# A change to a kernel

A Trainium2 kernel in Tile. Each change is traced through the code before it is run; then its result is given, and at the end why.

## The kernel

This version passes the check below.

~~~python
from contextlib import ExitStack
import concourse.bass as bass
import concourse.tile as tile
from concourse import mybir
from concourse.bass import ds, ts
from concourse._compat import with_exitstack
F32 = mybir.dt.float32
F16 = mybir.dt.float16
BF = mybir.dt.bfloat16
I32 = mybir.dt.int32
U16 = mybir.dt.uint16
AF = mybir.ActivationFunctionType
ALU = mybir.AluOpType
AX = mybir.AxisListType
QMID = 32.0
SUMS = 2.0**-13
LARGEST = 4.0
LEAST = 2.0**-100
EXPONENT = 0x7F800000
@with_exitstack
def adaln_ffn(ctx: ExitStack, tc: tile.TileContext, x, cond, cw, qw, ws, wz, bias, out):
    nc = tc.nc
    B, C, T = x.shape
    _, NK, D = cw.shape
    N = qw.shape[2]
    P = 128
    NP = B // 2
    NG = NP // 2
    KT = T // P
    LO, HI = slice(0, C), slice(C, P)
    WARM = 36
    WARM_2 = 50
    xf = x.rearrange("(i j) c t -> (j c) i t", j=2)
    of = out.rearrange("(i j) c t -> (j c) i t", j=2)
    const = ctx.enter_context(tc.tile_pool(name="const", bufs=1))
    xp = ctx.enter_context(tc.tile_pool(name="xp", bufs=6))
    ap = ctx.enter_context(tc.tile_pool(name="ap", bufs=2))
    hp = ctx.enter_context(tc.tile_pool(name="hp", bufs=2))
    sp = ctx.enter_context(tc.tile_pool(name="sp", bufs=4))
    qp = ctx.enter_context(tc.tile_pool(name="qp", bufs=3))
    ps_h = ctx.enter_context(tc.tile_pool(name="ps_h", bufs=1, space=bass.MemoryType.PSUM))
    ps_o = ctx.enter_context(tc.tile_pool(name="ps_o", bufs=2, space=bass.MemoryType.PSUM))
    ps_s = ctx.enter_context(tc.tile_pool(name="ps_s", bufs=2, space=bass.MemoryType.PSUM))
    ctx.enter_context(tc.manual_schedule())
    ctx.enter_context(nc.allow_low_precision("bounds of magnitudes alone"))
    xts = {}
    def load_pair(p):
        g, i = divmod(p, 2)
        if i == 0:
            xts[g] = xp.tile([P, 2, T], F32, name="xt")
        nc.sync.dma_start(xts[g][:, i, :], xf[:, p, :])
    def load_x(g):
        xts[g] = xp.tile([P, 2, T], F32, name="xt")
        nc.sync.dma_start(xts[g], xf[:, 2 * g : 2 * g + 2, :])
    NW = qw.shape[1] // P
    qrs = {}
    def load_q(w):
        qrs[w] = qp.tile([P, N], U16, name="qr", bufs=NW)
        nc.sync.dma_start(qrs[w], qw[0, ts(w, P), :])
    w32 = const.tile([P, NK, D], F32, name="w32")
    cb = const.tile([P, B], I32, name="cb")
    zsb = const.tile([P, N], F32, name="zsb")
    scb = const.tile([P, N], F32, name="scb")
    bib = const.tile([P, N], F32, name="bib")
    nc.scalar.dma_start(w32[LO], cw)
    nc.sync.dma_start(w32[HI], cw)
    load_pair(0)
    load_q(0)
    load_q(1)
    nc.sync.dma_start(cb, cond.partition_broadcast(P))
    load_pair(1)
    load_q(2)
    load_q(3)
    one = const.tile([P, 2], F32, name="one")
    nc.vector.memset(one, 0.0)
    nc.scalar.activation(one, one, AF.Copy, bias=1.0)
    ones = const.tile([P, P], BF, name="ones")
    nc.gpsimd.memset(ones, 0.0)
    for h in (LO, HI):
        nc.gpsimd.memset(ones[h, h], SUMS)
    spread = const.tile([NK, P], F32, name="spread")
    nc.gpsimd.memset(spread, LARGEST)
    off = const.tile([P, P], I32, name="off")
    nc.gpsimd.iota(off, pattern=[[1, P]], base=0, channel_multiplier=-1)
    eye = const.tile([P, P], F32, name="eye")
    nc.vector.tensor_scalar(eye, off, 0, None, ALU.is_equal)
    kio = const.tile([P, NK], I32, name="kio")
    nc.gpsimd.iota(kio, pattern=[[1, NK]], base=0, channel_multiplier=0)
    def powers(sums, up, down, pool):
        at_least = pool.tile([P, sums.shape[1]], F32, name="at_least")
        nc.vector.tensor_scalar(at_least, sums, LEAST, None, ALU.max)
        nc.vector.tensor_scalar(
            down.bitcast(I32), at_least.bitcast(I32), EXPONENT, EXPONENT, ALU.bitwise_and, ALU.bitwise_xor
        )
        nc.vector.tensor_scalar(up.bitcast(I32), at_least.bitcast(I32), EXPONENT, None, ALU.bitwise_and)
    qT = const.tile([P, KT, N], F16, name="qT")
    qis = {}
    def unpack(kt):
        qis[kt] = qp.tile([P, N], U16, name="qi")
        if kt in (2, 3):
            nc.vector.tensor_scalar(qis[kt], qrs[kt - 2], 6, 63, ALU.logical_shift_right, ALU.bitwise_and)
        else:
            nc.vector.tensor_scalar(qis[kt], qrs[kt if kt < 2 else kt - 2], 63, None, ALU.bitwise_and)
    def centre(kt, eng):
        if eng is nc.scalar:
            nc.scalar.activation(qT[:, kt, :], qis[kt], AF.Copy, bias=-QMID)
        else:
            eng.tensor_scalar(qT[:, kt, :], qis[kt], 1.0, -QMID, ALU.mult, ALU.add)
    tab = const.tile([P, NK, 2, D], F16, name="tab")
    wup = const.tile([P, NK], F32, name="wup")
    wdn = const.tile([P, NK], F32, name="wdn")
    wsc = const.tile([P, NK, D], F32, name="wsc")
    wmx = const.tile([P, NK], F32, name="wmx")
    tmp = {}
    def weights_largest():
        nc.vector.tensor_reduce(wmx, w32, AX.X, ALU.max, apply_absolute_value=True)
    def weights_turn():
        pt = ps_s.tile([NK, P], F32, name="pt", tag="s")
        nc.tensor.matmul(pt, lhsT=wmx, rhs=eye, start=True, stop=True)
        tmp["pt"] = pt
    def weights_diagonal():
        most = const.tile([NK, 1], F32, name="most")
        nc.vector.tensor_reduce(most, tmp["pt"], AX.X, ALU.max)
        diag = const.tile([NK, NK], F32, name="diag")
        nc.vector.tensor_scalar(diag, eye[0:NK, 0:NK], most[:, 0:1], None, ALU.mult)
        tmp["diag"] = diag
    def weights_bounds():
        pw = ps_s.tile([P, NK], F32, name="pw", tag="s")
        nc.tensor.matmul(pw, lhsT=spread, rhs=tmp["diag"], start=True, stop=True)
        tmp["pw"] = pw
    def weights_powers():
        powers(tmp["pw"], wup, wdn, const)
    def weights_scaled():
        nc.vector.tensor_tensor(wsc, w32, wdn.unsqueeze(2).to_broadcast([P, NK, D]), ALU.mult)
    def weights_high():
        nc.scalar.copy(tab[:, :, 0, :], wsc)
    def weights_low():
        nc.vector.tensor_tensor(tab[:, :, 1, :], wsc, tab[:, :, 0, :], ALU.subtract)
    cp = const.tile([P, NP], I32, name="cp")
    wupb = const.tile([P, NP], F32, name="wupb")
    hot = const.tile([P, NP, NK], F32, name="hot")
    def weights_of_pairs():
        cbv = cb.rearrange("p (i j) -> p i j", j=2)
        for j, h in enumerate((LO, HI)):
            nc.vector.tensor_copy(cp[h], cbv[h, :, j])
        nc.vector.tensor_tensor(
            hot, cp.unsqueeze(2).to_broadcast([P, NP, NK]), kio.unsqueeze(1).to_broadcast([P, NP, NK]), ALU.is_equal
        )
        nc.vector.tensor_tensor(hot, hot, wup.unsqueeze(1).to_broadcast([P, NP, NK]), ALU.mult)
        nc.vector.tensor_reduce(wupb, hot, AX.X, ALU.add)
    wsts = {}
    def select(g):
        for p in (2 * g, 2 * g + 1):
            wst = sp.tile([P, 2, 2, D], F16, name="wst")
            for j in range(2):
                k = nc.gpsimd.value_load(cb[0:1, 2 * p + j : 2 * p + j + 1], min_val=0, max_val=NK - 1)
                nc.gpsimd.tensor_copy(wst[:, :, j, :], tab[:, ds(k, 1), :, :].rearrange("p o a d -> p (o a) d"))
            wsts[p] = wst
    st = {}
    BOTH = slice(0, 2)
    def magnitudes(g, i):
        if i == 0:
            st[g] = {
                "l1": sp.tile([P, 2], BF, name="l1"),
                "xs": sp.tile([P, 2], F32, name="xs"),
                "up": sp.tile([P, 2], F32, name="up"),
                "down": sp.tile([P, 2], F32, name="down"),
                "hf": ap.tile([P, 2, T], F16, name="hf"),
                "lf": ap.tile([P, 2, T], F16, name="lf"),
                "xa": ap.tile([P, 2, 2, T], F16, name="xa"),
            }
        junk = ap.tile([P, T], BF, name="junk", bufs=1)
        nc.scalar.activation(junk, xts[g][:, i, :], AF.Abs, accum_out=st[g]["l1"][:, i : i + 1])
    def bounds(g, sl=BOTH):
        pl = ps_s.tile([P, 2], F32, name="pl", tag="s")
        nc.tensor.matmul(pl[:, sl], lhsT=ones, rhs=st[g]["l1"][:, sl], start=True, stop=True)
        st[g]["pl"] = pl
    def scales(g, sl=BOTH):
        powers(st[g]["pl"][:, sl], st[g]["up"][:, sl], st[g]["down"][:, sl], sp)
    def unscales(g):
        st[g]["u"] = sp.tile([P, 2], F32, name="u")
        nc.vector.scalar_tensor_tensor(
            st[g]["u"], st[g]["up"], 0.25, wupb[:, 2 * g : 2 * g + 2], ALU.mult, ALU.mult
        )
    ALL = slice(0, T)
    HALVES = [slice(0, T // 2), slice(T // 2, T)]
    def split_1(g, i, ts_=ALL, sums=None):
        nc.scalar.activation(
            st[g]["hf"][:, i, ts_],
            xts[g][:, i, ts_],
            AF.Copy,
            scale=st[g]["down"][:, i : i + 1],
            accum_out=st[g]["xs"][:, i : i + 1] if sums is None else sums,
        )
    def split_2(g, i, ts_=ALL):
        nc.vector.scalar_tensor_tensor(
            st[g]["lf"][:, i, ts_],
            xts[g][:, i, ts_],
            st[g]["down"][:, i : i + 1],
            st[g]["hf"][:, i, ts_],
            ALU.mult,
            ALU.subtract,
        )
    def stack_high(g, sl=BOTH, ts_=ALL):
        hf, xa = st[g]["hf"], st[g]["xa"]
        nc.sync.dma_start(xa[LO, sl, 0, ts_], hf[LO, sl, ts_])
        nc.sync.dma_start(xa[HI, sl, 1, ts_], hf[HI, sl, ts_])
    def stack_low(g, sl=BOTH, ts_=ALL):
        lf, xa = st[g]["lf"], st[g]["xa"]
        nc.sync.dma_start(xa[HI, sl, 0, ts_], lf[LO, sl, ts_])
        nc.sync.dma_start(xa[LO, sl, 1, ts_], lf[HI, sl, ts_])
    def split_sums(g):
        xs = st[g]["xs"]
        xh = sp.tile([P, 2, 2], F16, name="xh")
        for j, (h, o) in enumerate(((LO, HI), (HI, LO))):
            nc.scalar.copy(xh[h, :, j], xs[h, :])
            for i in range(2):
                s = slice(i, i + 1)
                nc.scalar.activation(xh[o, s, j], xh[h, s, j], AF.Identity, bias=xs[h, s], scale=-1.0)
        st[g]["xh"] = xh
    def feature_sums(g):
        xh = st[g]["xh"]
        pu = ps_s.tile([P, 2, 2], F32, name="pu", tag="s")
        for i in range(2):
            for a in range(2):
                nc.tensor.matmul(
                    pu[:, i, :],
                    lhsT=wsts[2 * g + i][:, a].rearrange("p j d -> p (j d)"),
                    rhs=xh[:, i, :],
                    start=(a == 0),
                    stop=(a == 1),
                )
        st[g]["pu"] = pu
    def unscale_sums(g):
        hs = sp.tile([P, 2], F32, name="hs")
        for j, h in enumerate((LO, HI)):
            nc.vector.tensor_tensor(hs[h, :], st[g]["pu"][h, :, j], st[g]["u"][h, :], ALU.mult)
        st[g]["hs"] = hs
    hs_pair = {}
    def stage1(p):
        g, i = divmod(p, 2)
        ph = ps_h.tile([P, KT, 2, D], F32, name="ph")
        for kt in range(KT):
            for j in range(2):
                for a in range(2):
                    nc.tensor.matmul(
                        ph[:, kt, j, :],
                        lhsT=st[g]["xa"][:, i, j, ts(kt, P)],
                        rhs=wsts[p][:, a, j, :],
                        start=(a == 0),
                        stop=(a == 1),
                    )
        return ph.rearrange("p k j d -> p k (j d)")
    def stage1_high(p, ph, kts=slice(0, KT)):
        if p not in hs_pair:
            hs_pair[p] = [hp.tile([P, KT, P], F16, name="hh"), hp.tile([P, KT, P], F16, name="hl")]
        nc.scalar.copy(hs_pair[p][0][:, kts, :], ph[:, kts, :])
    def stage1_low(p, ph, kts=slice(0, KT)):
        hh, hl = hs_pair[p]
        nc.vector.tensor_tensor(hl[:, kts, :], ph[:, kts, :], hh[:, kts, :], ALU.subtract)
    pos = {}
    def products(po, p, kts, ks, cols, at):
        for kt in kts:
            for k in ks:
                for c, a in zip(cols, at):
                    nc.tensor.matmul(
                        po[:, a],
                        lhsT=hs_pair[p][k][:, kt, :],
                        rhs=qT[:, kt, c],
                        start=(kt == 0 and k == 0),
                        stop=(kt == KT - 1 and k == 1),
                    )
    BANKS = [slice(0, 512), slice(512, N)]
    def stage2_tiles(p, kts, ks=range(2)):
        if p not in pos:
            pos[p] = ps_o.tile([P, N], F32, name="po", tag="po")
        products(pos[p], p, kts, ks, BANKS, BANKS)
    def stage2(p):
        pos[p] = ps_o.tile([P, N], F32, name="po", tag="po")
        for c in BANKS:
            products(pos[p], p, range(KT), range(2), [c], [c])
    def add_bias(p):
        g, i = divmod(p, 2)
        xt = xts[g][:, i, :]
        nc.gpsimd.tensor_tensor(xt, xt, bib, ALU.add)
    def zero_points(p):
        g, i = divmod(p, 2)
        zt = ap.tile([P, N], F32, name="zt")
        nc.scalar.activation(zt, zsb, AF.Copy, scale=st[g]["hs"][:, i : i + 1])
        xt = xts[g][:, i, :]
        nc.gpsimd.tensor_tensor(xt, xt, zt, ALU.add)
    def scale_out(p, cols=slice(0, N), po=None):
        g, i = divmod(p, 2)
        po = pos[p][:, cols] if po is None else po
        nc.vector.scalar_tensor_tensor(po, po, st[g]["u"][:, i : i + 1], scb[:, cols], ALU.mult, ALU.mult)
    def accumulate(p, cols=slice(0, N), po=None):
        g, i = divmod(p, 2)
        po = pos[p][:, cols] if po is None else po
        nc.vector.tensor_tensor(xts[g][:, i, cols], po, xts[g][:, i, cols], ALU.add)
    def store(p, cols=slice(0, N)):
        g, i = divmod(p, 2)
        nc.sync.dma_start(of[:, p, cols], xts[g][:, i, cols])
    pc = ps_s.tile([P, P], F32, name="pc", tag="s")
    FIRST, SECOND = slice(0, 1), slice(1, 2)
    LOWER, UPPER = slice(0, KT // 2), slice(KT // 2, KT)
    def warm(n):
        for _ in range(n):
            nc.tensor.matmul(pc, lhsT=ones, rhs=ones, start=True, stop=True)
    warm(WARM)
    weights_largest()
    weights_turn()
    magnitudes(0, 0)
    weights_diagonal()
    warm(8)
    weights_bounds()
    bounds(0, FIRST)
    scales(0, FIRST)
    weights_powers()
    weights_scaled()
    halves = sp.tile([P, 2], F32, name="halves")
    for n, c in enumerate(HALVES):
        split_1(0, 0, c, halves[:, n : n + 1])
        stack_high(0, FIRST, c)
    weights_high()
    for c in HALVES:
        split_2(0, 0, c)
        stack_low(0, FIRST, c)
    nc.scalar.activation(st[0]["xs"][:, 0:1], halves[:, 0:1], AF.Identity, bias=halves[:, 1:2])
    weights_low()
    select(0)
    for w in range(4, NW):
        load_q(w)
    load_pair(2)
    magnitudes(0, 1)
    pc = ps_s.tile([P, P], F32, name="pc", tag="s")
    warm(WARM_2)
    bounds(0, SECOND)
    scales(0, SECOND)
    split_1(0, 1)
    stack_high(0, SECOND)
    for kt in range(2):
        unpack(kt)
        centre(kt, nc.vector)
    warm(8)
    ph = stage1(0)
    unpack(2)
    centre(2, nc.vector)
    unpack(3)
    stage1_high(0, ph, LOWER)
    stage1_low(0, ph, LOWER)
    stage1_high(0, ph, UPPER)
    centre(3, nc.vector)
    stage1_low(0, ph, UPPER)
    split_2(0, 1)
    stack_low(0, SECOND)
    load_pair(3)
    nc.sync.dma_start(scb, ws.rearrange("n o -> (n o)").partition_broadcast(P))
    nc.sync.dma_start(bib, bias.partition_broadcast(P))
    nc.sync.dma_start(zsb, wz.rearrange("n o -> (n o)").partition_broadcast(P))
    load_x(2)
    unpack(4)
    centre(4, nc.scalar)
    unpack(5)
    centre(5, nc.scalar)
    unpack(6)
    centre(6, nc.vector)
    unpack(7)
    centre(7, nc.vector)
    magnitudes(1, 0)
    stage2_tiles(0, range(0, 4), [0])
    stage2_tiles(0, range(0, 4), [1])
    stage2_tiles(0, range(4, 7))
    ph = stage1(1)
    split_sums(0)
    stage1_high(1, ph, LOWER)
    stage1_high(1, ph, UPPER)
    weights_of_pairs()
    stage1_low(1, ph, LOWER)
    stage1_low(1, ph, UPPER)
    unscales(0)
    magnitudes(1, 1)
    stage2_tiles(0, range(7, KT))
    bounds(1)
    feature_sums(0)
    scales(1)
    unscales(1)
    unscale_sums(0)
    for i in range(2):
        split_1(1, i)
        split_2(1, i)
        s = slice(i, i + 1)
        stack_high(1, s)
        stack_low(1, s)
    add_bias(0)
    add_bias(1)
    select(1)
    split_sums(1)
    load_x(3)
    nc.scalar.activation(zsb, zsb, AF.Copy, bias=QMID, scale=-1.0)
    nc.gpsimd.tensor_tensor(zsb, zsb, scb, ALU.mult)
    magnitudes(2, 0)
    magnitudes(2, 1)
    def window(p):
        g, i = divmod(p, 2)
        late = p == 1
        if late:
            stage2_tiles(1, range(0, 4))
        if p + 1 < NP:
            ph = stage1(p + 1)
        if i == 1 and g + 2 < NG:
            bounds(g + 2)
        if i == 1 and g + 1 < NG:
            feature_sums(g + 1)
        scale_out(p - 1)
        if i == 1 and g + 2 < NG:
            scales(g + 2)
            unscales(g + 2)
        if i == 1 and g + 1 < NG:
            unscale_sums(g + 1)
        if p + 1 < NP:
            stage1_high(p + 1, ph)
        accumulate(p - 1)
        if p > 2:
            store(p - 1)
        if p + 1 < NP:
            stage1_low(p + 1, ph)
        if i == 0:
            if g + 3 < NG:
                load_x(g + 3)
            if g + 1 < NG:
                split_sums(g + 1)
            if g + 2 < NG:
                magnitudes(g + 2, 0)
                magnitudes(g + 2, 1)
            if g + 1 < NG:
                add_bias(p + 2)
                add_bias(p + 3)
            if g + 2 < NG:
                select(g + 2)
        else:
            if g + 2 < NG:
                for n in range(2):
                    split_1(g + 2, n)
                    split_2(g + 2, n)
                stack_high(g + 2)
                stack_low(g + 2)
            if late:
                for n in range(2):
                    add_bias(2 + n)
                zero_points(0)
                zero_points(1)
                store(0)
            if g + 1 < NG:
                zero_points(p + 1)
                zero_points(p + 2)
            if late:
                select(2)
        if late:
            stage2_tiles(1, range(4, KT))
        elif p < NP - 1:
            stage2(p)
        if p == 2:
            store(1)
    for p in range(1, NP):
        window(p)
    p = NP - 1
    for cols, pool, tag in ((slice(0, 512), ps_o, "po"), (slice(512, 768), ps_h, "ph"), (slice(768, N), ps_o, "po")):
        po = pool.tile([P, cols.stop - cols.start], F32, name="pe", tag=tag)
        products(po, p, range(KT), range(2), [cols], [slice(0, cols.stop - cols.start)])
        scale_out(p, cols, po)
        accumulate(p, cols, po)
        store(p, cols)
_FIELDS = 4
def _by_field(a):
    return a.reshape(*a.shape[:-1], -1, _FIELDS).swapaxes(-1, -2).reshape(a.shape)
def _by_feature(a):
    return a.reshape(*a.shape[:-1], _FIELDS, -1).swapaxes(-1, -2).reshape(a.shape)
def _words(a):
    halves = a.astype("<i4", copy=False).reshape(len(a), -1, 3).view("<u2").reshape(len(a), -1, 3, 2)
    return _by_field(halves.transpose(3, 2, 1, 0).reshape(2, -1, len(a)))
_LAYOUTS = {
    "x": _by_field,
    "itok_B_0_15": lambda a: a,
    "L0_cond_weights": lambda a: a.transpose(1, 0, 2),
    "L0_ffn_qweight": _words,
    "L0_ffn_weight_scale": lambda a: _by_field(a[:, 0])[:, None],
    "L0_ffn_weight_zero_point": lambda a: _by_field(a[:, 0])[:, None],
    "L0_ffn_bias": _by_field,
}
_OUTS = [((64, 64, 1024), "float32")]
def kernel(**inputs):
    import numpy as _np
    import concourse.bacc as _bacc
    import concourse.tile as _tile
    from concourse import mybir as _mybir
    from concourse.bass_utils import run_bass_kernel_spmd as _run
    nc = _bacc.Bacc("TRN2", target_bir_lowering=False, num_devices=1)
    arrays, args = {}, []
    for name, layout in _LAYOUTS.items():
        a = _np.ascontiguousarray(layout(_np.ascontiguousarray(inputs[name])))
        arrays[f"in_{name}_dram"] = a
        args.append(nc.dram_tensor(f"in_{name}_dram", a.shape, _mybir.dt.from_np(a.dtype), kind="ExternalInput").ap())
    for i, (shape, dtype) in enumerate(_OUTS):
        dt = _mybir.dt.from_np(_np.dtype(dtype))
        args.append(nc.dram_tensor(f"out_{i}_dram", shape, dt, kind="ExternalOutput").ap())
    with _tile.TileContext(nc) as tc:
        adaln_ffn(tc, *args)
    r = _run(nc, [arrays], core_ids=[0])
    got = tuple(_np.ascontiguousarray(_by_feature(_np.asarray(r.results[0][f"out_{i}_dram"]))) for i in range(len(_OUTS)))
    return got[0]
~~~

## The check

Each version is built for the chip and then run in the instruction-level simulator with its race detector on. The run must end, and the outputs must be finite and agree with the reference within bounds. A version can fail by a data race, a semaphore race, a deadlock, NaN or inf, wrong values, a read of memory that it has not written, or a refusal by the build. The simulator fills memory that was never written with NaN and refuses most reads of bytes that still belong to an earlier tile. Tile gives a tile its slot at its first write; tiles of one tag take their slots in the order in which the code first writes them, while other ready work may be reordered; a deadlock over slots is found when the kernel is built.

## Change 1, to the kernel above

~~~diff
--- before.py
+++ after.py
@@ -28,12 +28,11 @@
     NG = NP // 2
     KT = T // P
     LO, HI = slice(0, C), slice(C, P)
-    WARM = 36
-    WARM_2 = 50
+    WARM = 46
     xf = x.rearrange("(i j) c t -> (j c) i t", j=2)
     of = out.rearrange("(i j) c t -> (j c) i t", j=2)
     const = ctx.enter_context(tc.tile_pool(name="const", bufs=1))
-    xp = ctx.enter_context(tc.tile_pool(name="xp", bufs=6))
+    xp = ctx.enter_context(tc.tile_pool(name="xp", bufs=7))
     ap = ctx.enter_context(tc.tile_pool(name="ap", bufs=2))
     hp = ctx.enter_context(tc.tile_pool(name="hp", bufs=2))
     sp = ctx.enter_context(tc.tile_pool(name="sp", bufs=4))
@@ -60,39 +59,51 @@
     w32 = const.tile([P, NK, D], F32, name="w32")
     cb = const.tile([P, B], I32, name="cb")
     zsb = const.tile([P, N], F32, name="zsb")
+    zsc = const.tile([P, N], F32, name="zsc")
     scb = const.tile([P, N], F32, name="scb")
     bib = const.tile([P, N], F32, name="bib")
-    nc.scalar.dma_start(w32[LO], cw)
-    nc.sync.dma_start(w32[HI], cw)
+    nc.scalar.dma_start(cb, cond.partition_broadcast(P))
+    nc.sync.dma_start(w32[LO], cw)
+    nc.scalar.dma_start(w32[HI], cw)
     load_pair(0)
     load_q(0)
     load_q(1)
-    nc.sync.dma_start(cb, cond.partition_broadcast(P))
     load_pair(1)
-    load_q(2)
-    load_q(3)
+    for w in range(2, NW):
+        load_q(w)
+    load_pair(2)
+    load_pair(3)
+    nc.sync.dma_start(scb, ws.rearrange("n o -> (n o)").partition_broadcast(P))
+    nc.sync.dma_start(zsb, wz.rearrange("n o -> (n o)").partition_broadcast(P))
+    dummy = const.tile([P, P], BF, name="dummy")
+    nc.vector.memset(dummy, 1.0)
     one = const.tile([P, 2], F32, name="one")
     nc.vector.memset(one, 0.0)
     nc.scalar.activation(one, one, AF.Copy, bias=1.0)
+    wbd = const.tile([P, 2, P], F32, name="wbd")
+    nc.gpsimd.memset(wbd, 0.0)
     ones = const.tile([P, P], BF, name="ones")
     nc.gpsimd.memset(ones, 0.0)
     for h in (LO, HI):
         nc.gpsimd.memset(ones[h, h], SUMS)
+    all_ones = const.tile([P, P], BF, name="all_ones")
+    nc.gpsimd.memset(all_ones, SUMS)
+    half = const.tile([P, 2], F32, name="half")
+    nc.gpsimd.memset(half, 0.0)
+    for j, h in enumerate((LO, HI)):
+        nc.gpsimd.memset(half[h, j : j + 1], 1.0)
     spread = const.tile([NK, P], F32, name="spread")
     nc.gpsimd.memset(spread, LARGEST)
     off = const.tile([P, P], I32, name="off")
     nc.gpsimd.iota(off, pattern=[[1, P]], base=0, channel_multiplier=-1)
     eye = const.tile([P, P], F32, name="eye")
     nc.vector.tensor_scalar(eye, off, 0, None, ALU.is_equal)
-    kio = const.tile([P, NK], I32, name="kio")
-    nc.gpsimd.iota(kio, pattern=[[1, NK]], base=0, channel_multiplier=0)
-    def powers(sums, up, down, pool):
-        at_least = pool.tile([P, sums.shape[1]], F32, name="at_least")
-        nc.vector.tensor_scalar(at_least, sums, LEAST, None, ALU.max)
+    def powers(sums, up, down):
+        nc.vector.tensor_scalar(sums, sums, LEAST, None, ALU.max)
         nc.vector.tensor_scalar(
-            down.bitcast(I32), at_least.bitcast(I32), EXPONENT, EXPONENT, ALU.bitwise_and, ALU.bitwise_xor
+            down.bitcast(I32), sums.bitcast(I32), EXPONENT, EXPONENT, ALU.bitwise_and, ALU.bitwise_xor
         )
-        nc.vector.tensor_scalar(up.bitcast(I32), at_least.bitcast(I32), EXPONENT, None, ALU.bitwise_and)
+        nc.vector.tensor_scalar(up.bitcast(I32), sums.bitcast(I32), EXPONENT, None, ALU.bitwise_and)
     qT = const.tile([P, KT, N], F16, name="qT")
     qis = {}
     def unpack(kt):
@@ -129,39 +140,34 @@
         nc.tensor.matmul(pw, lhsT=spread, rhs=tmp["diag"], start=True, stop=True)
         tmp["pw"] = pw
     def weights_powers():
-        powers(tmp["pw"], wup, wdn, const)
+        powers(tmp["pw"], wup, wdn)
     def weights_scaled():
         nc.vector.tensor_tensor(wsc, w32, wdn.unsqueeze(2).to_broadcast([P, NK, D]), ALU.mult)
     def weights_high():
         nc.scalar.copy(tab[:, :, 0, :], wsc)
     def weights_low():
         nc.vector.tensor_tensor(tab[:, :, 1, :], wsc, tab[:, :, 0, :], ALU.subtract)
-    cp = const.tile([P, NP], I32, name="cp")
-    wupb = const.tile([P, NP], F32, name="wupb")
-    hot = const.tile([P, NP, NK], F32, name="hot")
-    def weights_of_pairs():
-        cbv = cb.rearrange("p (i j) -> p i j", j=2)
+    wsts, wugs = {}, {}
+    def select_pair(p):
+        g, i = divmod(p, 2)
+        if i == 0:
+            wsts[g] = sp.tile([P, 2, 2, 2, D], F16, name="wst")
+            wugs[g] = sp.tile([P, 2], F32, name="wug")
         for j, h in enumerate((LO, HI)):
-            nc.vector.tensor_copy(cp[h], cbv[h, :, j])
-        nc.vector.tensor_tensor(
-            hot, cp.unsqueeze(2).to_broadcast([P, NP, NK]), kio.unsqueeze(1).to_broadcast([P, NP, NK]), ALU.is_equal
-        )
-        nc.vector.tensor_tensor(hot, hot, wup.unsqueeze(1).to_broadcast([P, NP, NK]), ALU.mult)
-        nc.vector.tensor_reduce(wupb, hot, AX.X, ALU.add)
-    wsts = {}
+            k = nc.gpsimd.value_load(cb[0:1, 2 * p + j : 2 * p + j + 1], min_val=0, max_val=NK - 1)
+            nc.gpsimd.tensor_copy(wsts[g][:, i, :, j, :], tab[:, ds(k, 1), :, :].rearrange("p o a d -> p (o a) d"))
+            nc.gpsimd.tensor_copy(wugs[g][h, i : i + 1], wup[h, ds(k, 1)])
     def select(g):
         for p in (2 * g, 2 * g + 1):
-            wst = sp.tile([P, 2, 2, D], F16, name="wst")
-            for j in range(2):
-                k = nc.gpsimd.value_load(cb[0:1, 2 * p + j : 2 * p + j + 1], min_val=0, max_val=NK - 1)
-                nc.gpsimd.tensor_copy(wst[:, :, j, :], tab[:, ds(k, 1), :, :].rearrange("p o a d -> p (o a) d"))
-            wsts[p] = wst
+            select_pair(p)
     st = {}
     BOTH = slice(0, 2)
     def magnitudes(g, i):
-        if i == 0:
+        if g not in st:
             st[g] = {
                 "l1": sp.tile([P, 2], BF, name="l1"),
+                "u": sp.tile([P, 2], F32, name="u"),
+                "hs": sp.tile([P, 2], F32, name="hs"),
                 "xs": sp.tile([P, 2], F32, name="xs"),
                 "up": sp.tile([P, 2], F32, name="up"),
                 "down": sp.tile([P, 2], F32, name="down"),
@@ -176,12 +182,13 @@
         nc.tensor.matmul(pl[:, sl], lhsT=ones, rhs=st[g]["l1"][:, sl], start=True, stop=True)
         st[g]["pl"] = pl
     def scales(g, sl=BOTH):
-        powers(st[g]["pl"][:, sl], st[g]["up"][:, sl], st[g]["down"][:, sl], sp)
+        powers(st[g]["pl"][:, sl], st[g]["up"][:, sl], st[g]["down"][:, sl])
     def unscales(g):
-        st[g]["u"] = sp.tile([P, 2], F32, name="u")
-        nc.vector.scalar_tensor_tensor(
-            st[g]["u"], st[g]["up"], 0.25, wupb[:, 2 * g : 2 * g + 2], ALU.mult, ALU.mult
-        )
+        nc.vector.scalar_tensor_tensor(st[g]["u"], st[g]["up"], 0.25, wugs[g], ALU.mult, ALU.mult)
+    def scales_in_full(g):
+        pl = st[g]["pl"]
+        powers(pl, pl, st[g]["down"])
+        nc.vector.scalar_tensor_tensor(st[g]["u"], pl, 0.25, wugs[g], ALU.mult, ALU.mult)
     ALL = slice(0, T)
     HALVES = [slice(0, T // 2), slice(T // 2, T)]
     def split_1(g, i, ts_=ALL, sums=None):
@@ -225,17 +232,82 @@
             for a in range(2):
                 nc.tensor.matmul(
                     pu[:, i, :],
-                    lhsT=wsts[2 * g + i][:, a].rearrange("p j d -> p (j d)"),
+                    lhsT=wsts[g][:, i, a].rearrange("p j d -> p (j d)"),
                     rhs=xh[:, i, :],
                     start=(a == 0),
                     stop=(a == 1),
                 )
         st[g]["pu"] = pu
     def unscale_sums(g):
-        hs = sp.tile([P, 2], F32, name="hs")
         for j, h in enumerate((LO, HI)):
-            nc.vector.tensor_tensor(hs[h, :], st[g]["pu"][h, :, j], st[g]["u"][h, :], ALU.mult)
-        st[g]["hs"] = hs
+            nc.vector.tensor_tensor(st[g]["hs"][h, :], st[g]["pu"][h, :, j], st[g]["u"][h, :], ALU.mult)
+    xm = const.tile([P, 2], F32, name="xm")
+    wm = const.tile([P, 2], F32, name="wm")
+    pb = const.tile([P, 2, 2], BF, name="pb")
+    updown = const.tile([P, 2, 2, 2], F32, name="updown")
+    def early_select():
+        ks = []
+        for p in range(2):
+            for j, h in enumerate((LO, HI)):
+                k = nc.gpsimd.value_load(cb[0:1, 2 * p + j : 2 * p + j + 1], min_val=0, max_val=NK - 1)
+                nc.gpsimd.tensor_copy(wbd[h, p, h], w32[h, ds(k, 1), :].rearrange("p o d -> p (o d)"))
+                ks.append((p, h, k))
+        for p, h, k in ks:
+            nc.gpsimd.tensor_copy(wm[h, p : p + 1], wmx[h, ds(k, 1)])
+    def early_sums(p):
+        if 0 not in st:
+            st[0] = {n: const.tile([P, 2], F32, name=n + "0") for n in ("xs", "u", "hs")}
+        junk = ap.tile([P, T], BF, name="junk", bufs=1)
+        nc.scalar.activation(junk, xts[0][:, p, :], AF.Copy, accum_out=st[0]["xs"][:, p : p + 1])
+    def early_largest(p):
+        nc.vector.tensor_reduce(xm[:, p : p + 1], xts[0][:, p, :], AX.X, ALU.max, apply_absolute_value=True)
+    def early_rows(p):
+        nc.vector.tensor_scalar(pb[:, p, :], half, xm[:, p : p + 1], wm[:, p : p + 1], ALU.mult, ALU.mult)
+    def early_bounds(p):
+        pl = ps_s.tile([P, 2], F32, name="pl", tag="s")
+        nc.tensor.matmul(pl, lhsT=all_ones, rhs=pb[:, p, :], start=True, stop=True)
+        tmp["pl"] = pl
+    def early_scales(p):
+        powers(tmp["pl"], updown[:, p, 0, :], updown[:, p, 1, :])
+    def early_unscales(p):
+        for j, h in enumerate((LO, HI)):
+            nc.vector.tensor_scalar(st[0]["u"][h, p : p + 1], updown[h, p, 0, j : j + 1], 0.5, None, ALU.mult)
+    def early_stage1(p, ph):
+        for kt in range(KT):
+            nc.tensor.matmul(
+                ph[:, kt, :, :], lhsT=xts[0][:, p, ts(kt, P)], rhs=wbd[:, p, :], start=True, stop=True
+            )
+    def early_high(p, ph, kts):
+        if p not in hs_pair:
+            hs_pair[p] = [hp.tile([P, KT, P], F16, name="hh"), hp.tile([P, KT, P], F16, name="hl")]
+        for j, h in enumerate((LO, HI)):
+            nc.scalar.activation(
+                hs_pair[p][0][:, kts, h], ph[:, kts, j, :], AF.Copy, scale=updown[:, p, 1, j : j + 1]
+            )
+    def early_low(p, ph, kts):
+        hh, hl = hs_pair[p]
+        for j, h in enumerate((LO, HI)):
+            nc.vector.scalar_tensor_tensor(
+                hl[:, kts, h], ph[:, kts, j, :], updown[:, p, 1, j : j + 1], hh[:, kts, h], ALU.mult, ALU.subtract
+            )
+    def early_feature_sums(p):
+        s = slice(p, p + 1)
+        pu = ps_s.tile([P, 1], F32, name="pu", tag="s")
+        nc.tensor.matmul(pu, lhsT=wbd[:, p, :], rhs=st[0]["xs"][:, s], start=True, stop=True)
+        nc.vector.tensor_copy(st[0]["hs"][:, s], pu)
+    def early_zero_points(p):
+        zt = ap.tile([P, N], F32, name="zt")
+        nc.scalar.activation(zt, zsb, AF.Copy, scale=st[0]["hs"][:, p : p + 1])
+        tmp["zt", p] = zt
+    def early_out(p):
+        nc.vector.scalar_tensor_tensor(
+            pos[p], pos[p], st[0]["u"][:, p : p + 1], tmp["zt", p], ALU.mult, ALU.add
+        )
+        tmp["res", p] = const.tile([P, N], F32, name=f"res{p}")
+        nc.vector.tensor_tensor(tmp["res", p], pos[p], scb, ALU.mult)
+    def early_add(p):
+        xt = xts[0][:, p, :]
+        nc.gpsimd.tensor_tensor(xt, xt, tmp["res", p], ALU.add)
     hs_pair = {}
     def stage1(p):
         g, i = divmod(p, 2)
@@ -246,7 +318,7 @@
                     nc.tensor.matmul(
                         ph[:, kt, j, :],
                         lhsT=st[g]["xa"][:, i, j, ts(kt, P)],
-                        rhs=wsts[p][:, a, j, :],
+                        rhs=wsts[g][:, i, a, j, :],
                         start=(a == 0),
                         stop=(a == 1),
                     )
@@ -286,7 +358,7 @@
     def zero_points(p):
         g, i = divmod(p, 2)
         zt = ap.tile([P, N], F32, name="zt")
-        nc.scalar.activation(zt, zsb, AF.Copy, scale=st[g]["hs"][:, i : i + 1])
+        nc.scalar.activation(zt, zsc, AF.Copy, scale=st[g]["hs"][:, i : i + 1])
         xt = xts[g][:, i, :]
         nc.gpsimd.tensor_tensor(xt, xt, zt, ALU.add)
     def scale_out(p, cols=slice(0, N), po=None):
@@ -303,127 +375,137 @@
     pc = ps_s.tile([P, P], F32, name="pc", tag="s")
     FIRST, SECOND = slice(0, 1), slice(1, 2)
     LOWER, UPPER = slice(0, KT // 2), slice(KT // 2, KT)
-    def warm(n):
-        for _ in range(n):
-            nc.tensor.matmul(pc, lhsT=ones, rhs=ones, start=True, stop=True)
-    warm(WARM)
+    for _ in range(WARM):
+        nc.tensor.matmul(pc, lhsT=dummy, rhs=dummy, start=True, stop=True)
+    ph0 = ps_h.tile([P, KT, 2, D], F32, name="ph")
+    ph1 = ps_o.tile([P, KT, 2, D], F32, name="po", tag="po")
     weights_largest()
+    early_select()
+    early_sums(0)
+    early_largest(0)
+    early_rows(0)
+    early_stage1(0, ph0)
+    early_bounds(0)
+    unpack(0)
+    early_scales(0)
+    early_high(0, ph0, LOWER)
+    early_high(0, ph0, UPPER)
+    centre(0, nc.vector)
+    early_stage1(1, ph1)
     weights_turn()
-    magnitudes(0, 0)
+    unpack(1)
+    centre(1, nc.vector)
+    early_low(0, ph0, LOWER)
+    stage2_tiles(0, range(0, 2))
     weights_diagonal()
-    warm(8)
     weights_bounds()
-    bounds(0, FIRST)
-    scales(0, FIRST)
+    unpack(2)
+    centre(2, nc.scalar)
+    early_low(0, ph0, UPPER)
+    unpack(3)
+    centre(3, nc.vector)
     weights_powers()
-    weights_scaled()
-    halves = sp.tile([P, 2], F32, name="halves")
-    for n, c in enumerate(HALVES):
-        split_1(0, 0, c, halves[:, n : n + 1])
-        stack_high(0, FIRST, c)
-    weights_high()
-    for c in HALVES:
-        split_2(0, 0, c)
-        stack_low(0, FIRST, c)
-    nc.scalar.activation(st[0]["xs"][:, 0:1], halves[:, 0:1], AF.Identity, bias=halves[:, 1:2])
-    weights_low()
-    select(0)
-    for w in range(4, NW):
-        load_q(w)
-    load_pair(2)
-    magnitudes(0, 1)
-    pc = ps_s.tile([P, P], F32, name="pc", tag="s")
-    warm(WARM_2)
-    bounds(0, SECOND)
-    scales(0, SECOND)
-    split_1(0, 1)
-    stack_high(0, SECOND)
-    for kt in range(2):
-        unpack(kt)
-        centre(kt, nc.vector)
-    warm(8)
-    ph = stage1(0)
-    unpack(2)
-    centre(2, nc.vector)
-    unpack(3)
-    stage1_high(0, ph, LOWER)
-    stage1_low(0, ph, LOWER)
-    stage1_high(0, ph, UPPER)
-    centre(3, nc.vector)
-    stage1_low(0, ph, UPPER)
-    split_2(0, 1)
-    stack_low(0, SECOND)
-    load_pair(3)
-    nc.sync.dma_start(scb, ws.rearrange("n o -> (n o)").partition_broadcast(P))
-    nc.sync.dma_start(bib, bias.partition_broadcast(P))
-    nc.sync.dma_start(zsb, wz.rearrange("n o -> (n o)").partition_broadcast(P))
-    load_x(2)
+    stage2_tiles(0, range(2, 4))
+    early_largest(1)
+    early_rows(1)
+    early_bounds(1)
     unpack(4)
-    centre(4, nc.scalar)
+    centre(4, nc.vector)
+    early_scales(1)
+    magnitudes(1, 0)
     unpack(5)
     centre(5, nc.scalar)
+    early_high(1, ph1, LOWER)
+    early_high(1, ph1, UPPER)
+    stage2_tiles(0, range(4, 5))
+    bounds(1, FIRST)
+    stage2_tiles(0, range(5, 6))
     unpack(6)
     centre(6, nc.vector)
+    scales(1, FIRST)
     unpack(7)
-    centre(7, nc.vector)
-    magnitudes(1, 0)
-    stage2_tiles(0, range(0, 4), [0])
-    stage2_tiles(0, range(0, 4), [1])
-    stage2_tiles(0, range(4, 7))
-    ph = stage1(1)
-    split_sums(0)
-    stage1_high(1, ph, LOWER)
-    stage1_high(1, ph, UPPER)
-    weights_of_pairs()
-    stage1_low(1, ph, LOWER)
-    stage1_low(1, ph, UPPER)
-    unscales(0)
+    centre(7, nc.scalar)
+    split_1(1, 0)
+    stack_high(1, FIRST)
+    weights_scaled()
+    weights_high()
+    early_low(1, ph1, LOWER)
+    early_low(1, ph1, UPPER)
+    split_2(1, 0)
+    stack_low(1, FIRST)
+    load_x(2)
+    stage2_tiles(0, range(6, KT))
+    weights_low()
+    select_pair(2)
+    stage2_tiles(1, range(0, 2))
     magnitudes(1, 1)
-    stage2_tiles(0, range(7, KT))
-    bounds(1)
-    feature_sums(0)
-    scales(1)
+    bounds(1, SECOND)
+    scales(1, SECOND)
+    split_1(1, 1)
+    stack_high(1, SECOND)
+    nc.scalar.activation(zsb, zsb, AF.Copy, bias=QMID, scale=-1.0)
+    early_feature_sums(0)
+    early_zero_points(0)
+    early_unscales(0)
+    early_unscales(1)
+    split_2(1, 1)
+    stack_low(1, SECOND)
+    select_pair(3)
+    nc.sync.dma_start(bib, bias.partition_broadcast(P))
+    load_x(3)
+    stage2_tiles(1, range(2, 6))
+    ph = stage1(2)
+    stage2_tiles(1, range(6, KT))
+    early_out(0)
+    stage1_high(2, ph)
+    stage1_low(2, ph)
     unscales(1)
-    unscale_sums(0)
-    for i in range(2):
-        split_1(1, i)
-        split_2(1, i)
-        s = slice(i, i + 1)
-        stack_high(1, s)
-        stack_low(1, s)
-    add_bias(0)
-    add_bias(1)
-    select(1)
-    split_sums(1)
-    load_x(3)
-    nc.scalar.activation(zsb, zsb, AF.Copy, bias=QMID, scale=-1.0)
-    nc.gpsimd.tensor_tensor(zsb, zsb, scb, ALU.mult)
+    early_sums(1)
     magnitudes(2, 0)
     magnitudes(2, 1)
+    select(2)
+    nc.gpsimd.tensor_tensor(zsc, zsb, scb, ALU.mult)
+    split_sums(1)
     def window(p):
         g, i = divmod(p, 2)
-        late = p == 1
-        if late:
-            stage2_tiles(1, range(0, 4))
+        late = p == 2
         if p + 1 < NP:
             ph = stage1(p + 1)
+        if late:
+            early_feature_sums(1)
+            early_zero_points(1)
+            bounds(2)
+            feature_sums(1)
         if i == 1 and g + 2 < NG:
             bounds(g + 2)
         if i == 1 and g + 1 < NG:
             feature_sums(g + 1)
-        scale_out(p - 1)
+        if late:
+            early_out(1)
+            scales_in_full(2)
+            unscale_sums(1)
+        else:
+            scale_out(p - 1)
         if i == 1 and g + 2 < NG:
-            scales(g + 2)
-            unscales(g + 2)
+            scales_in_full(g + 2)
         if i == 1 and g + 1 < NG:
             unscale_sums(g + 1)
         if p + 1 < NP:
             stage1_high(p + 1, ph)
-        accumulate(p - 1)
-        if p > 2:
+        if not late:
+            accumulate(p - 1)
             store(p - 1)
         if p + 1 < NP:
             stage1_low(p + 1, ph)
+        if late:
+            for n in range(2):
+                split_1(2, n)
+                split_2(2, n)
+            stack_high(2)
+            stack_low(2)
+            for n in range(2):
+                add_bias(2 + n)
+                zero_points(2 + n)
         if i == 0:
             if g + 3 < NG:
                 load_x(g + 3)
@@ -444,24 +526,17 @@
                     split_2(g + 2, n)
                 stack_high(g + 2)
                 stack_low(g + 2)
-            if late:
-                for n in range(2):
-                    add_bias(2 + n)
-                zero_points(0)
-                zero_points(1)
-                store(0)
             if g + 1 < NG:
                 zero_points(p + 1)
                 zero_points(p + 2)
-            if late:
-                select(2)
-        if late:
-            stage2_tiles(1, range(4, KT))
-        elif p < NP - 1:
+        if p in (4, 6):
+            add_bias(p // 2 - 2)
+        if p in (5, 7):
+            early_add(p // 2 - 2)
+            store(p // 2 - 2)
+        if p < NP - 1:
             stage2(p)
-        if p == 2:
-            store(1)
-    for p in range(1, NP):
+    for p in range(2, NP):
         window(p)
     p = NP - 1
     for cols, pool, tag in ((slice(0, 512), ps_o, "po"), (slice(512, 768), ps_h, "ph"), (slice(768, N), ps_o, "po")):
~~~

### Trace

1. Hunks in order. `xp` goes from 6 to 7 bufs and `WARM` becomes 46. `zsc`, `dummy`, `wbd`, `all_ones` and `half` are new const tiles, and the DMAs are reordered. `powers` works in place on `sums`. `wupb`, `hot`, `cp` and `kio` go, replaced by `wugs`; `wst` becomes one tile per group. `u` and `hs` are made in `magnitudes`. `scales_in_full` writes `up` into PSUM `pl`. The `early_*` functions handle pairs 0 and 1 by fp32 matmul. `zero_points` reads `zsc`. The prologue is rewritten; windows start at 2, with `late = p == 2`; pairs 0 and 1 are finished in windows 4 to 7.

2. Space. KT=8, N=T=1024, and NW=6 from `qrs[kt - 2]` at kt=7. PSUM: `ps_h` 1×4096 B is 2 banks, `ps_o` 2×4096 B is 4, `ps_s` is 2, total 8. `ph1` sits under tag "po" at 8·2·64·4 = 4096 B, the same size. SBUF per partition: xp 57,344; ap 43,008; hp 8,192; qr and qi 18,432; const about 44,500 plus 768·NK; sp about 5,000. With NK=16 (suggested by the input name, not printed) that is about 189,000 against roughly 212,000. There is room.

3. Does `wbd` hold the right operand? It is memset to 0 on GpSimd, then `wbd[h, p, h]` receives `w32[h, ds(k, 1), :]`, so rows 0–63 fill columns 0–63 and rows 64–127 fill columns 64–127. The memset and copies touch the same partitions per core, and Tile orders them. The matmul with `lhsT=xts[0][:, p, ts(kt, P)]` gives [t, (j d)], the layout that `stage1` gives. The output is `ph[:, kt, :, :]`, 2×64 contiguous against 128 rhs columns. Element counts agree; whether the builder demands equal rank is not printed. Each kt is 512 B; four kt fill a bank, and none crosses one. `start=True` on each clears bits only, and nothing accumulates over them.

4. Early scale. `pb[:, p, j]` = half·xm·wm; `all_ones` sums it over all partitions times 2^-13, so every partition has both halves' bounds. `down` is 2^(128-e) when the sum lies in [2^(e-127), 2^(e-126)), so sum·down < 4 and |h·down| is at most about 4·8192 = 32768, under fp16's maximum. up·down = 2, and `early_unscales` uses 0.5. Partitions of `ph` are t, and `updown[:, p, 1, j : j + 1]` is the same on all partitions: correct. `u[h, p]` takes column j for half h, also correct. The two pointer scalars of `early_rows` are both F32. `wm` is read after GpSimd wrote it from `wmx`, which `weights_largest` wrote before `early_select`.

5. Early output algebra. hs = wbdᵀ·xs, unscaled. `zsb` becomes 32−z before `early_zero_points(0)`. `early_out` gives (pos·u + zt)·scb, that is s·Σh(q−z). `early_add` adds x+bias. In the ordinary path `zsc` = (32−z)·s, written before window 2, where it is first read. Does `xs` column 1 exist by `early_feature_sums(1)`? `early_sums(1)` is in the prologue, before `add_bias(1)` at window 6. Fine.

6. Operand rules. In `early_low`, `early_out` and `res` one tensor is PSUM and the other SBUF. GpSimd touches only SBUF: `w32`, `wmx`, `wup`, `wbd`, `wm`, `res` and `xt` are all SBUF. `powers(pl, pl, down)` writes PSUM as I32, a 4-byte dtype, legal by the Trainium skill's page on PSUM. The order inside is max, then down, then up over itself, so `down` reads `pl` before `up` overwrites it.

7. Tag "s", two slots: pc, pl(0), pt, pw, pl(1), pl(1 FIRST), pl(1 SECOND), pu(0). pt takes pc's slot after the warm matmuls. pw needs pl(0) or pt, read by `early_scales(0)` and `weights_diagonal`, both earlier. pl(1) comes after both, and `weights_powers` precedes it. In window 2: pu(1) is copied out at once, then pl(2), then pu of group 1 in pu(1)'s slot. Could the third tile wait on a later reader? The `tensor_copy` into `hs` is already issued, so no cycle. From window 3, pl and pu are two tiles, each consumed in the window.

8. Tag "po": ph1 is first written in `early_stage1(1, ph1)`, before pos[0]. pos[1] needs ph1's slot; its last reader, `early_low(1, ph1, UPPER)`, precedes `stage2_tiles(1, range(0, 2))`. pos[2] at window 2 follows `early_out(0)`; pos[3] at window 3 follows `early_out(1)`. "ph": `stage1(2)` follows `early_low(0, ph0, UPPER)`. "hh"/"hl": pair 2 follows `stage2_tiles(0, range(6, KT))`, and pair 3 follows pair 1's last products.

9. Products against their inputs. range(0,2) follows centre 0, 1 and `early_low` LOWER. range(2,4) follows centre 2, 3. range(4,5) follows centre 4 and low UPPER. range(5,6) follows centre 5; range(6,8) follows 6 and 7. `start` is only at kt=0, k=0, once per bank. Pair 1 is split 0–1, 2–5, 6–7, complete.

10. Group 1. `select_pair(2)` comes after `weights_low` and `weights_powers`; `wsts[1][:, i, :, j, :]` matches the reads `[:, i, a, j, :]`. `unscales(1)` reads `wugs[1]`, whose four pieces (2 halves × 2 columns) are written by `select_pair(2)` and `(3)`, both before it. `up` columns 0 and 1 come from `scales` FIRST and SECOND. `split_sums(1)` follows both `split_1(1, ·)`.

11. Windows. At p=2: `bounds(2)` after `magnitudes(2, ·)`; `scales_in_full(2)` after `select(2)`; the splits of group 2 precede `add_bias(4)`, `add_bias(5)` and `split_sums(2)`. `add_bias(2)`, `(3)` and zero points 2, 3 precede `accumulate(2)` at window 3. At p=3: `scales_in_full(3)` uses wugs[3] from window 2. Middle, p=10: select(7), and scales_in_full(7) at 11. Last, p=31: no stage1, scale_out(30), then the tail does pair 31. Stores: 2..30 in windows 3..31, pairs 0 and 1 at windows 5 and 7 (5//2−2=0, 7//2−2=1), 31 in the tail. All 32 are stored.

12. xp slots: groups 0..6 fill seven; load_x(7) is in window 8, after store(1) in window 7. load_x(8) in window 10 follows store(3) in window 4. For ap, xa[3] in window 3 follows `stage1(3)` in window 2. `zt`: the third use follows `early_out(0)`.

13. `st[g]["up"]` is never written for g≥2. A slot is given at first write, so it takes none and nothing reads it. Removed names `wupb`, `kio`, `warm`, `halves` have no remaining reader.

14. Weighing. No fault was found. The riskiest new access is the reuse of ph1's "po" slot by pos[1], closed by `early_low(1, ph1, UPPER)` standing before `stage2_tiles(1, range(0, 2))`. What stays open is only the rank of the `ph[:, kt, :, :]` output, a possible refusal. The forecast is a pass.

Verdict before the run: it passes the check (chance of passing: 83 in 100).

### Result

The version passed the check. It also gave the right result on a Trainium2 chip.

## Why change 1 passed

A near version deadlocked:

~~~text
DeadlockException: Deadlock detected!
Tile pu_645 (needed by I-646, InstMatmult from kernel.py::296) is waiting for a slot of tag 's' of pool 'ps_s' (bufs=2); all of that tag's slots are held by pl_638, pu_640.
If the tiles on a line above must be live at the same time, raise bufs= for their tag or give some of them another tag.
  line 581, in kernel: with _tile.TileContext(nc) as tc:
~~~

From that version to this one:

~~~diff
--- before.py
+++ after.py
@@ -473,4 +473,6 @@
             ph = stage1(p + 1)
         if late:
+            early_feature_sums(1)
+            early_zero_points(1)
             bounds(2)
             feature_sums(1)
@@ -480,6 +482,4 @@
             feature_sums(g + 1)
         if late:
-            early_feature_sums(1)
-            early_zero_points(1)
             early_out(1)
             scales_in_full(2)
~~~

Window 2 is the one window that opens three tiles of tag "s", which has two slots. The rule, from the message and the stated slot behaviour, is that a third tile needs one of the first two to have been used for the last time.

Here `early_feature_sums(1)` comes first. Its `pu` ends at its own `nc.vector.tensor_copy(st[0]["hs"][:, s], pu)`, before `scales_in_full(2)` and `unscale_sums(1)` on the same Vector queue. `bounds(2)` and `feature_sums(1)` can then take the two slots, and their readers wait for no later tile.

The near version placed `early_feature_sums(1)` after both. `pl_638` and `pu_640` were held, as the message says. Their readers `scales_in_full(2)` and `unscale_sums(1)` stand later than the copy of `pu_645` and behind `early_out(1)`, which also needs `early_zero_points(1)`, hence that copy. The matmul I-646 into `pu_645` waited for a slot that only those later reads would free. The cycle was found at build, so no program existed.

The trace in hindsight. The forecast was right. Step 7 decided it: it lists pu(1), pl(2) and group 1's pu in that order and closes the cycle with the `tensor_copy` already issued. One clause of step 3 is false: the `wbd` memset starts at partition 0 and the copies for `HI` start at partition 64. The Q7 cores of a Pool compute instruction are counted from the operand's start partition, so different cores write partitions 64–127 in the two. What keeps them safe is the ordering by Tile that the same sentence names. The other steps hold. Step 14 names the "po" slot of `pos[1]` as the riskiest access; its closing line is sound, but the near version's failure lies in tag "s". The run settles step 3's doubt about the rank of `ph[:, kt, :, :]`: the build accepts it. It also shows that the tiles of step 2 fit, though not that the guessed NK=16 is right.

To carry over. When a prologue's reordering brings an extra PSUM tile into a window, count the tiles of its tag between first write and last use. Check that at least one holder's last use comes, in queue order, before anything that depends on the next tile.
